# A change to a kernel

A Trainium2 kernel in raw Bass. Each change is traced through the code before it is run; then its result is given, and at the end why.

## The inputs

From the reference program:

~~~python
kernel_name = 'mk_gnn_preln_d4_gnn_r32_cd4fd2'
~~~

The reference program's inputs, by name, type and shape:

~~~text
x: float32 [3125, 64]
src: int32 [53125]
dst: int32 [53125]
edge_attr_64: float32 [53125, 64]
edge_weight: float32 [53125]
L1_gnn_W: float32 [64, 64]
L1_gnn_b: float32 [64]
L2_gnn_W_self: float32 [64, 64]
L2_gnn_W_neigh: float32 [64, 64]
L3_gnn_msg_W1: float32 [192, 128]
L3_gnn_msg_b1: float32 [128]
L3_gnn_msg_W2: float32 [128, 64]
L3_gnn_msg_b2: float32 [64]
L3_gnn_node_W1: float32 [128, 128]
L3_gnn_node_b1: float32 [128]
L3_gnn_node_W2: float32 [128, 64]
L3_gnn_node_b2: float32 [64]
L3_gnn_ln_scale: float32 [64]
L3_gnn_ln_offset: float32 [64]
~~~

## The kernel

This version passes the check below. Parts that the changes do not touch are left out, as marked.

~~~python
from contextlib import ExitStack
import concourse.bass as bass
from concourse import mybir
F32 = mybir.dt.float32
F16 = mybir.dt.float16
BF16 = mybir.dt.bfloat16
I32 = mybir.dt.int32
ALU = mybir.AluOpType
ACT = mybir.ActivationFunctionType
AX = mybir.AxisListType
N = 3125
E = 53125
D = 64
HID = 128
P = 128
NC = -(-N // P)
# ... lines 17 to 21 left out
G = 4
Q = 4
IT = T // (G * Q)
ROUNDS = -(-NC // 4)
# ... lines 26 to 34 left out
PC = NC * PW
PS = 8
# ... lines 37 to 42 left out
TK = T + KC
NOWHERE = 4000
NO_KEY = 512
GW = 42
RP = 3 * GW
SPAN = 4 * P
HIGH = -(-N // SPAN)
# ... lines 50 to 53 left out
SCALE = 1024.0
# ... lines 55 to 61 left out
IT1 = 12
NB = (T - IT1 * Q * G) // (2 * PS)
# ... lines 64 to 67 left out
SUMS1 = Q * IT1 + PS * NB
# ... lines 69 to 87 left out
GP = 125
PASS_DEG, PASS_L0, PASS_L1, PASS_L2, PASS_L3 = 0, 1, 4, 5, 6
NPASS = 7
def general_path(nc, sem, base_row, x, src, dst, edge_attr, edge_weight, w1, b1, w2s, w2n, mw1, mb1, mw2, mb2,
                 nw1, nb1, nw2, nb2, ln_scale, ln_offset, out):
    with ExitStack() as ctx:
        def sb(name, shape, dt=F32):
            return ctx.enter_context(nc.sbuf_tensor(name, shape, dt))
# ... lines 96 to 103 left out
        drel = sb("general_drel", [P, 4 * P])
        src_i = sb("general_src_i", [P, 4 * P], I32)
        wcol = sb("general_wcol", [P, 4 * P])
        ident = sb("general_ident", [P, P])
# ... lines 108 to 120 left out
        mb1_sb = sb("general_mb1_sb", [HID, 1])
        mw2_sb = sb("general_mw2_sb", [HID, D])
# ... lines 123 to 127 left out
        b1_bc = sb("general_b1_bc", [P, D])
# ... lines 129 to 139 left out
        deg = sb("general_deg", [GP, NC, 2])
# ... lines 141 to 157 left out
        hid_t = sb("general_hid_t", [HID, 2, G * P])
        msg = sb("general_msg", [P, 2, G, D])
        big = ctx.enter_context(nc.psum_tensor("general_big", [P, 4, 512], F32))
        seg = ctx.enter_context(nc.psum_tensor("general_seg", [P, 4, 512], F32))
        big_nodes = big[:, :, :].rearrange("p a b -> p (a b)")[0:GP, 0:NC * D].rearrange("p (c d) -> p c d", d=D)
        ld_edges, ld_x, ld_w = sem("ld_edges"), sem("ld_x"), sem("ld_w")
        fills = sem("fills")
        pads = sem("pads")
# ... lines 166 to 169 left out
        seg_done = [sem(f"seg_done{q}") for q in range(Q)]
# ... lines 171 to 177 left out
        hid_ready = [sem(f"hid_ready{r}") for r in range(2)]
        msg_done = [sem(f"msg_done{r}") for r in range(2)]
        msg_ready = [sem(f"msg_ready{r}") for r in range(2)]
        acc_step = sem("acc_step")
        dve_chain = sem("dve_chain")
        pool_chain = sem("pool_chain")
        acc_cleared = sem("acc_cleared")
# ... lines 185 to 188 left out
        ev = sem
# ... lines 190 to 350 left out
        def on_tensor(pe):
# ... lines 352 to 439 left out
            with pe.Fori(0, IT) as it:
                for s in range(Q + 3):
# ... lines 442 to 473 left out
                    if s >= 3:
                        q = s - 3
                        r, k = q % 2, it * 2 + q // 2
                        pe.wait_ge(msg_ready[r], 1 + k + 1)
                        pe.wait_ge(onehot_ready[q], n0 + it + 1)
                        pe.wait_ge(acc_step, Q * G - G + PASS_L3 * T + it * (Q * G) + q * G)
# ... lines 480 to 482 left out
                        op.then_inc(seg_done[q], 1)
            pe.wait_ge(acc_step, Q * G + NPASS * T)
# ... lines 485 to 499 left out
        def on_vector(dve):
            dve.sem_inc(acc_step, Q * G)
# ... lines 502 to 528 left out
            def edge_pass(n, weighted=False, acc=acc_t, rows=D, l3=False):
                with dve.Fori(0, IT) as it:
                    for q in range(Q):
                        base = it * (Q * G) + q * G
                        dve.wait_ge(seg_done[q], 1 + n * IT + it)
# ... lines 534 to 544 left out
                    for q in range(Q):
# ... lines 546 to 550 left out
                        dve.wait_ge(seg_done[q], 1 + n * IT + it + 1)
                        for j in range(G):
                            dve.wait_ge(acc_step, Q * G + n * T + base + j)
                            window = acc[:, bass.ds(nodes[j], W)]
                            dve.tensor_tensor(window, window, seg[0:rows, bank, j * W:(j + 1) * W], ALU.add).then_inc(acc_step, 1)
            dve.wait_ge(ld_edges, 9 * 16)
            dve.tensor_copy(src_t[:, :, :], raw_src[:, :, :]).then_inc(ev("src_t_ready"), 1)
            dve.tensor_tensor(drel_t[:, :, :], raw_dst[:, :, :], raw_dst[:, :, 0:1].broadcast_to([P, 4, P]), ALU.subtract).then_inc(ev("drel_t_ready"), 1)
            dve.wait_ge(ev("cols_ps"), 3)
            dve.tensor_copy(drel[:, :], big[:, 0, :]).then_inc(ev("edge_cols"), 1)
# ... lines 561 to 564 left out
            dve.tensor_copy(w2s_t[:, :], big[0:D, 3, 0:D]).then_inc(ev("w2_t"), 1)
            dve.tensor_copy(w2n_t[:, :], big[0:D, 3, D:2 * D]).then_inc(ev("w2_t"), 1)
            dve.wait_ge(ev("w2_t"), 2)
            dve.wait_ge(ld_x, 16)
            dve.wait_ge(fills, 7)
# ... lines 570 to 572 left out
            dve.wait_ge(ev("deg_ps"), 1)
# ... lines 574 to 610 left out
            for k in range(ROUNDS):
                chunks = min(4, NC - 4 * k)
                dve.wait_ge(ev("conv1_ps"), k + 1)
                dve.tensor_copy(h_t[:, 4 * k:4 * k + chunks, :],
                                seg[0:D, k % 4, 0:chunks * GP].rearrange("d (c p) -> d c p", p=GP)).then_inc(ev("conv1_t"), 1)
# ... lines 616 to 623 left out
            dve.sem_inc(ev("h_L2"), 1)
# ... lines 625 to 629 left out
            dve.wait_ge(ev("neigh_out"), 1)
# ... lines 631 to 647 left out
def dense_path(nc, sem, base_row, pair_row, x, src, dst, edge_attr, edge_weight, w1, b1, w2s, w2n, mw1, mb1, mw2, mb2,
               nw1, nb1, nw2, nb2, ln_scale, ln_offset, out):
    with ExitStack() as ctx:
        def sb(name, shape, dt=F32):
            return ctx.enter_context(nc.sbuf_tensor(name, shape, dt))
# ... lines 653 to 660 left out
        def carve(phase, n):
            at = carved[phase]
            carved[phase] = at + n
            assert at + n <= NC * AW // 2
            return a_words[:, at:at + n]
# ... lines 666 to 677 left out
        drel = sb("drel", [P, TK])
        src_i = sb("src_i", [P, TK], I32)
        wcol = sb("wcol", [P, TK])
        ident = sb("ident", [P, P])
# ... lines 682 to 685 left out
        iota_r = sb("iota_r", [P, PC], F16)
# ... lines 687 to 689 left out
        w2_t = sb("w2_t", [2 * D, D])
        b1_bc = sb("b1_bc", [P, D])
# ... lines 692 to 699 left out
        deg = sb("deg", [P, NC, 4])
# ... lines 701 to 717 left out
        nb = h_nb[:, :, 0:D]
# ... lines 719 to 735 left out
        assert keys_at // 2 + THR <= KEYS and N + GW <= NPAD <= KEYS and RP <= P
# ... lines 737 to 748 left out
        X = carve("l3", Q * G * 2 * D).rearrange("p (q j d) -> p q j d", q=Q, j=G)
        onehot3 = carve("l3", Q * G * GW).rearrange("p (q j w) -> p q j w", q=Q, j=G)
        onehot_t = carve("l3", Q * G * P // 2)[0:RP, :].bitcast(BF16).rearrange("p (q e) -> p q e", q=Q)
# ... lines 752 to 759 stand in the diff
        keys = carve("l3", NM * P // 2).bitcast(F16).rearrange("p (u e) -> p u e", u=NM)
        hot_low = carve("l3", NM * 2 * P).bitcast(F16).rearrange("p (u m e) -> p u m e", u=NM, m=4)
        chunk_of = carve("l3", NM * (HIGH + 1)).rearrange("p (u s) -> p u s", u=NM)[:, :, 0:HIGH]
        picked = carve("l3", HIGH * D).rearrange("p (s f) -> p s f", f=D)
        iota_4 = carve("l3", 4)
        y1_t = carve("l3", 4 * P)
        squares = carve("l3", D)
        mw1_se = carve("l3", HID)
# ... lines 768 to 775 stand in the diff
        nb2_bc = carve("l3", D)
        scale_bc = carve("l3", D)
        offset_bc = carve("l3", D)
# ... lines 779 to 806 left out
        big = ctx.enter_context(nc.psum_tensor("big", [P, 4, 512], F32))
        seg = ctx.enter_context(nc.psum_tensor("seg", [P, 4, 512], F32))
        big_nodes = big[:, :, :].rearrange("p a b -> p (a b)")[:, 0:NC * D].rearrange("p (c d) -> p c d", d=D)
        banks = [big[:, b, :] for b in range(4)] + [seg[:, b, :] for b in range(4)]
        ld_edges, ld_x, ld_w, ld_l3 = sem("dense_ld_edges"), sem("dense_ld_x"), sem("dense_ld_w"), sem("ld_l3")
        fills = sem("dense_fills")
        pads = sem("dense_pads")
# ... lines 814 to 821 left out
        seg_done = [sem(f"seg_done{q}") for q in range(Q)]
# ... lines 823 to 829 left out
        hid_ready = [sem(f"hid_ready{r}") for r in range(2)]
        msg_done = [sem(f"msg_done{r}") for r in range(2)]
        msg_ready = [sem(f"msg_ready{r}") for r in range(2)]
        acc_step = sem("acc_step")
# ... lines 834 to 838 left out
        ev = sem
# ... lines 840 to 857 left out
        def load_rows(eng, raw, flat):
            raw = raw.rearrange("p (c e) -> p c e", e=P)
            eng.dma_start(raw[:, 0:3, :], flat[0:3 * P * P].rearrange("(c p e) -> p c e", p=P, e=P)).then_inc(ld_edges, 16)
            eng.dma_start(raw[0:FULL - 3 * P, 3, :], flat[3 * P * P:FULL * P].rearrange("(p e) -> p e", e=P)).then_inc(ld_edges, 16)
            eng.dma_start(raw[FULL - 3 * P:T - 3 * P, 3, 0:TAIL], flat[FULL * P:E].rearrange("(p e) -> p e", p=1)).then_inc(ld_edges, 16)
        def load_edges(sp):
            sp.wait_ge(pads, 4)
            load_rows(sp, raw_dst, dst)
            load_rows(sp, raw_src, src)
            for c in range(4):
                groups = min(P // G, GROUPS - c * P // G)
                sp.dma_start(group_base[0:groups * G, c:c + 1],
                             bass.AP(dst.tensor, c * P * P, [[G * P, groups], [0, G], [1, 1]]),
                             allow_slow_non_contiguous=True).then_inc(ld_edges, 16)
            sp.dma_start(xs[:, 0:NC - 1, :], x[0:(NC - 1) * P, :].rearrange("(c p) d -> p c d", p=P)).then_inc(ld_x, 16)
            sp.wait_ge(ev("x_padded"), 1)
            sp.dma_start(xs[0:LASTN, NC - 1, :], x[(NC - 1) * P:N, :]).then_inc(ld_x, 16)
            for a, b in ((w1_sb[:, :], w1), (w2_cat[:, 0:D], w2n), (w2_cat[:, D:2 * D], w2s),
                         (b1_bc[:, :], b1.partition_broadcast(P))):
                sp.dma_start(a, b).then_inc(ld_w, 16)
        def early_done(eng):
            eng.wait_ge(ld_edges, 13 * 16)
            eng.wait_ge(bases_loaded, 8 * 16)
            eng.wait_ge(ld_x, 32)
            eng.wait_ge(ld_w, 16 * 4)
            eng.wait_ge(fills, FILLS)
        def load_bases(act):
            act.wait_ge(pads, 4)
# ... lines 886 to 895 left out
            act.wait_ge(fills, FILLS - 1)
            nc.scalar.copy(st_d[:, 0:1], ones[:, :]).then_inc(fills, 1)
        def on_sync(sp):
            for many, rows, flat in ((1, drel_16, drel_flat), (2, low_16, low_flat)):
                sp.wait_ge(ev("rows_16_ready"), many)
# ... lines 901 to 908 left out
            sp.wait_ge(ev("applied"), NB)
            sp.wait_ge(ev("spilled"), 16)
            for k in range(ROUNDS):
# ... lines 912 to 918 stand in the diff
            sp.dma_start(mw1_r, mw1[D:2 * D, :]).then_inc(ev("mw1_r_loaded"), 16)
            for a, b in ((mw1_se[0:D, :], mw1[0:D, :]), (mw1_se[D:2 * D, :], mw1[2 * D:3 * D, :]),
                         (mb1_sb, mb1.rearrange("(p a) -> p a", a=1)), (mw2_sb, mw2),
                         (nw1_ah[0:D, :], nw1[D:2 * D, :]), (nw1_ah[D:2 * D, :], nw1[0:D, :]),
# ... lines 923 to 929 stand in the diff
            def load_keys(m, tile, u):
                sp.wait_ge(senders_ready, m + 1)
                sp.dma_start(keys[:, u, :], low_flat[bass.ds(tile * P, P)].partition_broadcast(P)).then_inc(keys_loaded[u], 16)
# ... lines 933 to 936 left out
            def edge_loads(it, q, base, edges):
                sp.wait_ge(hid_done[q % 2], 1 + 2 * it + q // 2)
                if edges == G * P:
                    sp.dma_start(X[:, q, :, D:2 * D],
                                 edge_attr[bass.ds(base * P, G * P), :].rearrange("(j e) d -> e j d", e=P)).then_inc(edges_loaded[q], 16)
# ... lines 942 to 948 left out
                sp.dma_start(drel_bc[:, q, :], drel_flat[bass.ds(base * P, G * P)].partition_broadcast(RP)).then_inc(drel_loaded[q], 16)
            def node_loads(q, base):
                node = load_nodes(sp, base_row, base, 1, N - 1)[0]
                sp.dma_start(prw[:, q, :], pr_table[bass.ds(node, GW), :].rearrange("r (k h) -> (r k) h", k=3)).then_inc(prw_loaded[q], 16)
            sp.wait_ge(drel_stored, 64)
            sp.wait_ge(ev("x_cleared"), 1)
# ... lines 955 to 983 left out
        def pad_edges(pool):
            pool.memset(raw_dst[:, 3 * P:4 * P], NOWHERE).then_inc(pads, 1)
            pool.memset(raw_src[:, 3 * P:4 * P], 0).then_inc(pads, 1)
            pool.memset(raw_w[:, 3 * P:4 * P], 0.0).then_inc(pads, 1)
            pool.memset(group_base, 0)
            pool.memset(pair_base, 0)
            pool.memset(next_base, NOWHERE).then_inc(pads, 1)
            pool.memset(xs[:, NC - 1, :], 0.0).then_inc(ev("x_padded"), 1)
            pool.memset(ident[:, :], 0.0).then_inc(ev("ident_cleared"), 1)
            pool.wait_ge(ev("ident_cleared"), 1)
            pool.affine_select(out=ident[:, :], in_=ident[:, :], compare_op=ALU.not_equal, fill=1.0,
                               base=0, pattern=[[-1, P]], channel_multiplier=1).then_inc(fills, 1)
            for tile, pattern, per_partition in (
                    (starts, [[SUB, THR]], 0), (iota_p[:, :], [[1, 1]], 1), (iota_8[:, :, :], [[1, P], [0, 8]], 0),
                    (iota_43[:, :], [[1, 1]], 43), (iota_r[:, :], [[1, PC]], 0), (chunk_start[:, :], [[P, NC]], 0)):
                pool.iota(tile, pattern, base=0, channel_multiplier=per_partition,
                          allow_small_or_imprecise_dtypes=True).then_inc(fills, 1)
            pool.memset(ones[:, :], 1.0).then_inc(fills, 1)
            pool.memset(hot_l[:, 1, :, :], 0.0).then_inc(fills, 1)
        def on_gpsimd(pool):
# ... lines 1004 to 1008 left out
            def gathers(g, row, slot_free):
                pool.wait_ge(table_stored, 32 * (g + 1))
                with pool.Fori(0, (IT1, IT)[g]) as it:
                    for q in range(Q):
                        pool.wait_ge(idx_ready[q], g * IT1 + it + 1)
# ... lines 1014 to 1021 left out
            def rows_summed(it, q):
                pool.wait_ge(seg_done[q], 1 + it)
            def rows_transposed(it, q):
                pool.wait_ge(transposed[q % 2], 1 + 2 * it + q // 2)
            pool.wait_ge(ld_edges, 13 * 16)
# ... lines 1027 to 1050 left out
            def chunk_distance(c):
                firsts = load_nodes(pool, first_row, c * SUBS, SUBS, T)
                pool.wait_ge(hot_d_ready, c)
                for u in range(SUBS):
                    pool.tensor_tensor(rel[:, u * KS:(u + 1) * KS], dst_c[:, bass.ds(firsts[u], KS)],
                                       chunk_start[:, bass.ds(c, 1)].broadcast_to([P, KS]), ALU.subtract).then_inc(ev("rel_ready"), 1)
                pool.wait_ge(hot_d_used, c)
                for u in range(SUBS):
                    pool.tensor_copy(w_near[:, u * KS:(u + 1) * KS, :], w_parts[:, bass.ds(firsts[u], KS), :]).then_inc(ev("w_near_ready"), 1)
            chunk_distance(0)
# ... lines 1061 to 1070 stand in the diff
            peeled = NODES_LAG
            def one_step(it, s, first, last):
                for lag, f in stages:
                    if first <= s - lag < last:
                        f(it + (s - lag) // Q, (s - lag) % Q)
            for s in range(peeled * Q):
                one_step(0, s, 0, GROUPS)
            with eng.Fori(peeled, IT) as it:
                for s in range(Q):
                    one_step(it, s, -longest, Q)
            for s in range(longest):
                one_step(IT, s, -longest, 0)
                between(s)
        def nodes_done(it, q, at):
            return q == at and not (isinstance(it, int) and it < NODES_LAG)
        def copy_idx(it, q):
            nc.scalar.copy(idx[:, q, :], src_i[:, bass.ds(it * (Q * G) + q * G, G)]).then_inc(idx_ready[q], 1)
        def on_scalar(act):
            for free in x_t_ready + hid_ready + msg_ready:
                act.sem_inc(free, 1)
            act.sem_inc(window_kept, 4)
            act.wait_ge(ld_edges, 13 * 16)
            nc.scalar.copy(dst_t, raw_dst).then_inc(ev("dst_t_ready"), 1)
            act.wait_ge(ev("drel_t_ready"), 1)
            nc.scalar.copy(drel_16, drel_t).then_inc(ev("rows_16_ready"), 1)
# ... lines 1096 to 1098 left out
            act.wait_ge(ev("src_low_ready"), 1)
            nc.scalar.copy(low_16, src_low).then_inc(ev("rows_16_ready"), 1)
# ... lines 1101 to 1104 left out
            nc.scalar.copy(w2_t[:, :], banks[7][:, 0:D]).then_inc(ev("edge_cols"), 1)
# ... lines 1106 to 1108 left out
            def keep_windows(it, degrees):
                bases = load_nodes(act, pair_row, it * PS, PS, N - 1)
                for k in range(PS):
                    act.wait_ge(window_built, it * PS + (PS + 1 + k))
                    act.wait_ge(window_kept, it * PS + (k + 4))
                    nc.scalar.copy(A[:, :, bass.ds(bases[k], PW)],
                                   big[:, k % 4, 0:PC].rearrange("p (s d) -> p s d", d=PW)).then_inc(window_kept, 1)
                    if degrees and k == PS - 2:
                        act.wait_ge(hot_d_used, it)
                        nc.scalar.copy(deg[:, bass.ds(it - 1, 1), :], seg[:, 0:1, 0:4]).then_inc(ev("deg_kept"), 1)
# ... lines 1119 to 1123 left out
            def copy_turned2(k):
                n = min(4, NC - 4 * k) * P
                act.wait_ge(ev("h_ps_L2"), k + 1)
# ... lines 1127 to 1136 stand in the diff
                    act.wait_ge(ev("sums_ps"), n * ROUNDS + k + 1)
                    if n * ROUNDS + k >= 2:
                        act.wait_ge(ev("sums_nodes"), n * ROUNDS + k - 1)
                    nc.scalar.activation(sums_t[:, k % 2, 0:cols], seg[:, 2 + k % 2, 0:cols], ACT.Copy,
                                         scale=1.0 / SCALE).then_inc(ev("sums_t"), 1)
# ... lines 1142 to 1148 left out
            for k in range(ROUNDS):
                n = min(4, NC - 4 * k) * P
                act.wait_ge(ev("conv1_ps"), k + 1)
                nc.scalar.copy(acc_t[:, 4 * k * P:4 * k * P + n], seg[0:D, k % 2, 0:n]).then_inc(ev("conv1_t"), 1)
            def next_idx1(it, q):
                act.wait_ge(seg_done[q], 1 + it)
# ... lines 1155 to 1170 left out
            for q in range(Q):
                act.wait_ge(seg_done[q], 1 + IT1)
# ... lines 1173 to 1177 left out
            def copy_h(k):
                n = min(4, NC - 4 * k) * P
                act.wait_ge(ev("h_ps_L3"), k + 1)
                nc.scalar.copy(acc_mem[:, 4 * k * P:4 * k * P + n], seg[:, k % 4, 0:n]).then_inc(ev("h_t_L3"), 1)
# ... lines 1182 to 1192 left out
                copy_h(k)
            pr_high(3)
            for k in range(ROUNDS):
# ... lines 1196 to 1203 stand in the diff
                act.wait_ge(transposed[q % 2], 1 + 2 * it + q // 2)
                copy_idx(it, q)
            def copy_rows(it, q):
                r, k = q % 2, it * 2 + q // 2
                act.wait_ge(transposed[r], k + 3)
                act.wait_ge(hid_done[r], k + 2)
                nc.scalar.copy(x_t[:, r, :], big[:, r, :]).then_inc(x_t_ready[r], 1)
# ... lines 1211 to 1224 stand in the diff
            for free in seg_done + hid_done + msg_done:
                pe.sem_inc(free, 1)
            for free in hid_done:
# ... lines 1228 to 1232 left out
            pe.wait_ge(fills, FILLS)
            def turn_rows0(b, t, name):
                pe.wait_ge(ev(name + "_ready"), 1)
                for c in range(4):
                    op = nc.tensor.transpose(banks[b][:, c * P:(c + 1) * P], t[:, c * P:(c + 1) * P], ident[:, :])
# ... lines 1238 to 1251 left out
            pe.wait_ge(ld_w, 16 * 4)
            pe.wait_ge(ev("ranges_ready"), 1)
            nc.tensor.transpose(banks[7][:, 0:D], w2_cat[:, :], ident[0:D, 0:D]).then_inc(ev("w2_ps"), 1)
# ... lines 1255 to 1282 left out
            def turn2(k):
# ... lines 1284 to 1288 left out
                op.then_inc(ev("h_ps_L2"), 1)
# ... lines 1290 to 1295 left out
            def dense_sums(n):
# ... lines 1297 to 1300 left out
                def turn_round(k):
                    pe.wait_ge(ev("sums_t"), n * ROUNDS + k + 1)
                    if n == 3 and k >= 4:
                        pe.wait_ge(ev("rows2_read"), k - 3)
# ... lines 1305 to 1363 left out
            def apply_block(b, buf, q, early):
                if q == 0:
                    pe.wait_ge(window_kept, (b + ITB) * PS + (PS + 4))
                    pe.wait_ge(acc_step, sums_added((b + 1) * Q))
# ... lines 1368 to 1374 left out
            def group_sums(g):
# ... lines 1376 to 1378 left out
                if g >= 2:
                    pe.wait_ge(acc_step, sums_added(sum_step(g - 2) + ADD_LAG) + 1)
                for j in range(G):
                    op = nc.tensor.matmul(seg[0:D, q % 2, 0:GW], row1(q, j), onehot1[q][:, j, :],
                                          start=(j == 0), stop=(j == G - 1))
                op.then_inc(seg_done[q], 1)
# ... lines 1385 to 1391 left out
            for q in range(Q):
                apply_block(NB - 1, (NB - 1) % 2, q, False)
                if q == 1:
                    pe.wait_ge(acc_step, Q + SUMS1 - PS)
                    conv1_late(0, (9, 10, SIDE + 9, SIDE + 10, 11))
            pe.wait_ge(acc_step, Q + SUMS1)
            conv1_late(1, range(SIDE + 11, NC))
            dense_sums(3)
            for k in range(ROUNDS - 2, ROUNDS):
# ... lines 1401 to 1407 stand in the diff
                for k in ks:
                    if k >= 4:
                        pe.wait_ge(ev("h_t_L3"), k - 3)
                    for c in range(4 * k, min(4 * k + 4, NC)):
                        op = nc.tensor.transpose(seg[:, k % 4, (c % 4) * P:(c % 4 + 1) * P], h_nb[:, c, :], ident[:, :])
                    op.then_inc(ev("h_ps_L3"), 1)
                for k in ks:
# ... lines 1415 to 1417 left out
                    else:
                        pe.wait_ge(ev("rows2_read"), min(k + 4, ROUNDS - 1))
                    for c in range(4 * k, min(4 * k + 4, NC)):
# ... lines 1421 to 1427 stand in the diff
                u = MADE.index(q)
                pe.wait_ge(senders_ready, it * NM + (u + NM + 1))
                pe.wait_ge(rows_chosen, it * NM + (u + 1))
# ... lines 1431 to 1440 left out
            def node_hidden(it, q):
# ... lines 1442 to 1444 left out
                pe.wait_ge(acc_step, it * Q + (Q + SUMS1 - 2 * Q))
                pe.wait_ge(ev("node_weights_ready"), 1)
                nc.tensor.matmul(made[:, 0:P], nw1_ah, acc_mem[:, bass.ds(it * P - NODES_LAG * P, P)],
                                 start=True, stop=True).then_inc(ev("y1_ps"), 1)
            def turn_rows(it, q):
                r, k = q % 2, it * 2 + q // 2
                if q in MADE:
                    pe.wait_ge(gathered[q], it * (16 * G - 16) + (16 * G * IT1 + 16 * G - 16))
                    pe.wait_ge(rows_chosen, it * NM + (MADE.index(q) + 2))
                else:
                    pe.wait_ge(gathered[q], (it + (IT1 + 1)) * (16 * G))
                pe.wait_ge(edges_loaded[q], (it + 1) * 16)
                pe.wait_ge(x_t_ready[r], k + 1)
                for j in range(G):
                    op = nc.tensor.transpose(big[:, r, j * P:(j + 1) * P], X[:, q, j, :], ident[:, :])
                op.then_inc(transposed[r], 1)
            def hidden_sums(it, q):
                r, k = q % 2, it * 2 + q // 2
                pe.wait_ge(x_t_ready[r], k + 2)
                pe.wait_ge(hid_ready[r], k + 1)
                pe.wait_ge(onehot_t_ready[q], it + 1)
                pe.wait_ge(prw_loaded[q], (it + 1) * 16)
# ... lines 1467 to 1491 stand in the diff
            pe.wait_ge(ev("y1_ready"), last.start + 1)
            for c in range(4):
                op = nc.tensor.matmul(big[:, 0, c * D:(c + 1) * D], y1_t[:, c * P:(c + 1) * P], nw2_sb, start=True, stop=True)
            op.then_inc(ev("y1_used"), 1)
        def on_vector(dve):
            dve.sem_inc(acc_step, Q)
# ... lines 1498 to 1504 left out
            def per_feature(v):
                return v.rearrange("p (a d) -> p a d", a=1).broadcast_to([P, NC, D])
# ... lines 1507 to 1522 left out
            def weighted_hots1(it, q):
                dve.wait_ge(seg_done[q], it + 1)
                for j in range(G):
                    t = it * (Q * G) + (q * G + j)
                    op = dve.tensor_scalar(onehot1[q][:, j, :], iota_r[:, 0:GW], drel[:, bass.ds(t, 1)], wcol[:, bass.ds(t, 1)],
# ... lines 1528 to 1536 stand in the diff
                dve.wait_ge(seg_done[q], it + (2 + n * IT1))
                dve.wait_ge(acc_step, steps_done)
                window = acc_t[:, bass.ds(node, GW)]
                dve.tensor_tensor(window, window, sums, ALU.add).then_inc(acc_step, 1)
            def weighted_lanes(b, h):
                it = b + ITB
                tiles = bass.ds(b * (2 * PS) + (T1 + 8 * h), 8)
# ... lines 1544 to 1546 left out
                for m, part in enumerate((mantissa_hi, mantissa_lo)):
                    op = dve.tensor_tensor(hot_l1[:, h, m, :, :], lanes1,
                                           part[:, tiles].rearrange("p (a k) -> p a k", a=1).broadcast_to([P, P, 8]), ALU.mult)
                op.then_inc(lanes_ready, 1)
            def weighted_hots(b, q):
                it = b + ITB
                for k in (2 * q, 2 * q + 1):
                    dve.wait_ge(window_built, it * PS + (k + 5))
                    for j in range(2):
                        t = b * (2 * PS) + (T1 + 2 * k + j)
                        op = dve.tensor_scalar(hot_r1[:, 2 * (k % 4) + j, :], iota_r[:, :], key_r[:, bass.ds(t, 1)],
                                               scale1[:, bass.ds(t, 1)], ALU.is_equal, ALU.mult)
                    op.then_inc(hot_r_ready, 1)
            def add_pairs(b, buf, half, steps_done):
                nodes = load_nodes(dve, pair_row, b * PS + (T1 // 2 + 4 * half), 4, N - 1)
                dve.wait_ge(ev("applied"), b + 1)
                for i in range(4):
                    k = 4 * half + i
                    dve.wait_ge(acc_step, steps_done + i)
                    window = acc_t[:, bass.ds(nodes[i], PW)]
                    dve.tensor_tensor(window, window, seg[0:D, 2 + buf, k * PW:(k + 1) * PW], ALU.add).then_inc(acc_step, 1)
            def early_nodes(b, buf):
# ... lines 1569 to 1577 left out
                bias = b1_bc.rearrange("p (a d) -> p a d", a=1).broadcast_to([P, 2, D])
# ... lines 1579 to 1603 left out
            def senders(it, q):
# ... lines 1605 to 1617 left out
            def node_step(it, j, op):
                op.then_inc(ev("node_steps"), 1)
                dve.wait_ge(ev("node_steps"), it * NODE_STEPS + (j - NODES_LAG * NODE_STEPS))
            def node_norm(it, q):
# ... lines 1622 to 1624 left out
                node_step(it, 3, dve.tensor_reduce(st_c[:, bass.ds(it - NODES_LAG, 1)], squares, AX.X, ALU.add))
                node_step(it, 4, dve.tensor_tensor(node_of(nb, it), node_of(nb, it), one_node(scale_bc), ALU.mult))
                node_step(it, 5, dve.tensor_tensor(node_of(xs, it), node_of(xs, it), node_of(hs, it), ALU.add))
                node_step(it, 6, dve.tensor_tensor(node_of(xs, it), node_of(xs, it), one_node(offset_bc), ALU.add))
            def choose_rows(it, q):
# ... lines 1630 to 1634 left out
                dve.tensor_scalar(chunk_of[:, u, :], iota_r[:, 0:HIGH], src_high[:, bass.ds(t, 1)], None, ALU.is_equal).then_inc(ev("chunk_found"), 1)
                dve.wait_ge(ev("chunk_found"), m + 1)
                dve.wait_ge(rows_made, m + (NM + 1))
                dve.tensor_tensor(picked, made.rearrange("p (s f) -> p s f", f=D),
                                  chunk_of[:, u, :].rearrange("p (s a) -> p s a", a=1).broadcast_to([P, HIGH, D]), ALU.mult).then_inc(ev("picked"), 1)
                dve.wait_ge(ev("picked"), m + 1)
                dve.wait_ge(transposed[q % 2], 1 + 2 * it + q // 2)
                op = dve.tensor_reduce(X[:, q, 2, 0:D], picked.rearrange("p s f -> p f s"), AX.X, ALU.add)
                if nodes_done(it, q, 1):
                    op = node_step(it, 1, dve.tensor_tensor(node_of(nb, it), node_rows.rearrange("p (a d) -> p a d", a=1), one_node(nb2_bc), ALU.add))
                    dve.sem_inc(rows_chosen, 1)
# ... lines 1646 to 1656 stand in the diff
                dve.tensor_scalar(onehot_t[:, q, :], drel_bc[:, q, :], row_of[0:RP, 0:1], None, ALU.is_equal).then_inc(onehot_t_ready[q], 1)
            dve.wait_ge(ld_edges, 13 * 16)
            dve.wait_ge(bases_loaded, 8 * 16)
            dve.wait_ge(fills, FILLS)
            def rows_of(v):
                return v.rearrange("p (c e) -> p c e", e=P)
            def per_tile(v):
                return v.rearrange("p (c a) -> p c a", a=1).broadcast_to([P, 4, P])
# ... lines 1665 to 1671 left out
            dve.tensor_scalar(src_low, raw_src, SPAN - 1, None, ALU.bitwise_and).then_inc(ev("src_low_ready"), 1)
# ... lines 1673 to 1676 left out
            dve.wait_ge(ld_x, 32)
# ... lines 1678 to 1692 left out
            def window_hots(it, degrees):
                for h in range(2):
                    dve.wait_ge(window_built, it * PS + (5 + 4 * h))
                    same_as(hot_l[:, h, :, :], key_l[:, bass.ds(it * (2 * PS) + 8 * h, 8)], P, 8)
                    same_as(hot_b[:, h, :, :], key_b[:, bass.ds(it * PS + 4 * h, 4)], NC, 4).then_inc(lanes_ready, 1)
# ... lines 1698 to 1851 left out
            def third_norm(k):
                cols = slice(4 * k, min(4 * k + 4, NC))
                dve.wait_ge(ev("turn2_used"), k + 1)
                dve.tensor_tensor(xs[:, cols, :], xs[:, cols, :], round_rows(k)[:, 0:cols.stop - cols.start, :], ALU.add).then_inc(ev("rows2_read"), 1)
                dve.wait_ge(ev("rows2_read"), k + 1)
# ... lines 1857 to 1880 left out
            dve.sem_inc(ev("h_parts_ready"), 1)
            link(dve.tensor_scalar(src_high.bitcast(I32), src_i[:, 0:T], 9, None, ALU.logical_shift_right))
            link(dve.tensor_copy(src_high, src_high.bitcast(I32)))
            for k in range(ROUNDS + 1):
# ... lines 1885 to 1888 left out
                if k:
                    cols = slice(4 * k - 4, min(4 * k, NC))
                    dve.wait_ge(ev("pr_middle"), k)
# ... lines 1892 to 1898 stand in the diff
                invsqrt(st_b[:, cols], st_a[:, cols], st_d[:, cols])
            def scaled_out(part):
                cols = OUTS[part]
                link(dve.tensor_tensor(nb[:, cols, :], nb[:, cols, :], per_node(st_b)[:, cols, :], ALU.mult))
                dve.tensor_tensor(xs[:, cols, :], xs[:, cols, :], nb[:, cols, :], ALU.add).then_inc(ev("out_ready"), 1)
            def last_nodes(v):
                return v.rearrange("p (a d) -> p a d", a=1).broadcast_to([P, 4, D])
# ... lines 1906 to 1911 left out
                    link(dve.tensor_tensor(xs[:, cols, :], xs[:, cols, :], last_nodes(offset_bc), ALU.add))
            for weights, many in ((nw2_sb, HID), (nb2_bc, P)):
                link(dve.tensor_reduce(st_a[0:many, 0:1], weights, AX.X, ALU.add))
# ... lines 1915 to 1922 stand in the diff
            cols = OUTS[1]
            dve.wait_ge(ev("y1_used"), 1)
            link(dve.tensor_tensor(nb[:, cols, :], big[:, 0, 0:4 * D].rearrange("p (c d) -> p c d", d=D), last_nodes(nb2_bc), ALU.add))
            link(dve.tensor_tensor(cur[:, cols, :], nb[:, cols, :], nb[:, cols, :], ALU.mult))
            link(dve.tensor_reduce(st_c[:, cols], cur[:, cols, :], AX.X, ALU.add))
            link(dve.tensor_tensor(nb[:, cols, :], nb[:, cols, :], last_nodes(scale_bc), ALU.mult))
            last_norm(1)
            scaled_out(1)
# ... lines 1931 to 1938 stand in the diff
        sems = {}
        def sem(name):
            if name not in sems:
# ... lines 1942 to 1994 left out
        def _(dve):
# ... lines 1996 to 2010 left out
            dve.tensor_scalar(same[:, 0, T - 1:T], base_row[:, T1 - G:T1 - G + 1], PW - 0.5 - (SIDE * P - GW), None, ALU.add).then_inc(base_steps, 1)
            dve.wait_ge(base_steps, 12)
            dve.tensor_scalar(same[:, 0, :], same[:, 0, :], PW - 0.5, None, ALU.is_gt).then_inc(base_steps, 1)
            dve.tensor_scalar(same[:, 3, :], same[:, 3, :], GW - 0.5, None, ALU.is_gt).then_inc(base_steps, 1)
# ... lines 2015 to 2043 left out
~~~

## The check

Each version is built for the chip and then run in the instruction-level simulator with its race detector on. The run must end, and the outputs must be finite and agree with the reference within bounds. A version can fail by a data race, a semaphore race, a deadlock, NaN or inf, wrong values, a read of memory that it has not written, or a refusal by the build. The simulator fills memory that was never written with NaN and refuses most reads of bytes that still belong to an earlier tile.

## Change 1, to the kernel above

~~~diff
--- before.py
+++ after.py
@@ -752,8 +752,9 @@
         drel_bc = carve("l3", Q * G * P // 2)[0:RP, :].bitcast(F16).rearrange("p (q e) -> p q e", q=Q)
         prw = carve("l3", Q * HID // 2)[0:RP, :].bitcast(BF16).rearrange("p (q h) -> p q h", q=Q)
         x_t = carve("l3", 2 * G * P).rearrange("p (r e) -> p r e", r=2)
-        hid_t = carve("l3", 2 * G * P).rearrange("p (r e) -> p r e", r=2)
-        msg = carve("l3", Q * G * D).rearrange("p (q j d) -> p q j d", q=Q, j=G)
+        hid_t = carve("l3", Q * G * P).rearrange("p (q e) -> p q e", q=Q)
+        msg_t = carve("l3", G * P)
+        msg = carve("l3", Q * G * D).rearrange("p (h j r d) -> p h j r d", h=Q // 2, j=G, r=2)
         pr_parts = carve("l3", NC * 3 * HID // 2).bitcast(BF16).rearrange("p (c k h) -> p c k h", k=3, h=HID)
         pr_rest = carve("l3", NC * HID).rearrange("p (c h) -> p c h", h=HID)
         h_parts = carve("l3", NC * D).bitcast(F16).rearrange("p (k c f) -> p k c f", k=2, f=D)
@@ -768,8 +769,7 @@
         mw1_r = carve("l3", HID)[D:2 * D, :]
         mb1_sb = carve("l3", 1)
         mw2_sb = carve("l3", D)
-        mb2_bc = carve("l3", G * D)
-        mb2_below = carve("l3", G * D)
+        mb2_sb = carve("l3", 1)
         nw1_ah = carve("l3", HID)
         nb1_sb = carve("l3", 1)
         nw2_sb = carve("l3", D)
@@ -912,7 +912,6 @@
                 cols = slice(4 * k * P, min(4 * (k + 1) * P, WIDE))
                 sp.dma_start(A[:, SS:NC, cols], spill[:, :, cols]).then_inc(ev(f"reloaded{k}"), 16)
             sp.wait_ge(ev("parts_ready"), len(PIECES) + 2 * ROUNDS + 3)
-            sp.dma_start(b1_bc[:, :], mb2.partition_broadcast(P)).then_inc(ev("ld_b2"), 16)
             sp.wait_ge(table_ready, 3)
             sp.dma_start(table_nodes[:, HALVES[0], :], hs[:, HALVES[0], :]).then_inc(table_stored, 16)
             sp.wait_ge(ev("adjacency_over"), 1)
@@ -923,7 +922,7 @@
                          (nb1_sb, nb1.rearrange("(p a) -> p a", a=1)), (nw2_sb, nw2),
                          (nb2_bc, nb2.partition_broadcast(P)),
                          (scale_bc, ln_scale.partition_broadcast(P)), (offset_bc, ln_offset.partition_broadcast(P)),
-                         *((mb2_bc[:, j * D:(j + 1) * D], mb2.partition_broadcast(P)) for j in range(G))):
+                         *((mb2_sb[r * D:(r + 1) * D, :], mb2.rearrange("(p a) -> p a", a=1)) for r in range(2))):
                 sp.dma_start(a, b).then_inc(ld_l3, 16)
             sp.wait_ge(table_ready, 4)
             sp.dma_start(table_nodes[:, HALVES[1], :], hs[:, HALVES[1], :]).then_inc(table_stored, 16)
@@ -1061,10 +1060,17 @@
             with pool.Fori(1, NC) as c:
                 chunk_distance(c)
             gathers(0, row1, rows_summed)
+            def clear_sums(k):
+                pool.wait_ge(ev("h_ps_L2"), k + 1)
+                pool.memset(nb[:, 4 * k:min(4 * k + 4, NC), :], 0.0).then_inc(ev("sums_cleared"), 1)
+            for k in range(4):
+                clear_sums(k)
             pool.wait_ge(ev("adjacency_over"), 1)
             pool.memset(X[:, Q - 1, :, :], 0.0).then_inc(ev("x_cleared"), 1)
             pool.iota(iota_4, [[P, 4]], base=0, channel_multiplier=1, allow_small_or_imprecise_dtypes=True).then_inc(ev("chooser_ready"), 1)
             pool.wait_ge(ev("x_cleared"), 1)
+            for k in range(4, ROUNDS):
+                clear_sums(k)
             gathers(1, lambda q, j: X[:, q, j, 0:D], rows_transposed)
         def steps(eng, stages, between=lambda s: None):
             longest = max(lag for lag, _ in stages)
@@ -1127,10 +1133,6 @@
                 if k >= 2:
                     act.wait_ge(ev("turn2_used"), k - 1)
                 nc.scalar.copy(turn2_ring[:, k % 2, 0:n], seg[:, k % 2, 0:n]).then_inc(ev("h_t_L2"), 1)
-                act.wait_ge(ev("ld_b2"), 16)
-                for c in range(4 * k, min(4 * k + 4, NC)):
-                    op = nc.scalar.activation(nb[:, c, :], b1_bc[:, :], ACT.Copy, scale=deg[:, c, 0:1])
-                op.then_inc(ev("mb2_counted"), 1)
             def copy_sums(n):
                 for k in range(ROUNDS):
                     cols = min(4 * P, WIDE - 4 * k * P)
@@ -1196,8 +1198,7 @@
                 pr_middle(k)
                 if k + 4 < ROUNDS:
                     pr_high(k + 4)
-            act.wait_ge(ld_l3, 15 * 16)
-            nc.scalar.activation(mb2_below, mb2_bc, ACT.Copy, scale=-1.0).then_inc(ev("mb2_ready"), 1)
+            act.wait_ge(ld_l3, 13 * 16)
             def next_idx(it, q):
                 if isinstance(it, int) and it == 0:
                     return
@@ -1211,14 +1212,21 @@
             def hidden(it, q):
                 r, k = q % 2, it * 2 + q // 2
                 act.wait_ge(hid_done[r], k + 3)
-                act.wait_ge(msg_done[r], k + 1)
-                nc.scalar.activation(hid_t[:, r, :], big[:, 2 + r, :], ACT.Relu, bias=mb1_sb).then_inc(hid_ready[r], 1)
+                act.wait_ge(msg_done[0], k)
+                nc.scalar.activation(hid_t[:, q, :], big[:, 2 + r, :], ACT.Relu, bias=mb1_sb).then_inc(hid_ready[r], 1)
+            def message_relu(it, q):
+                if q % 2 == 0:
+                    return
+                k = it * 2 + q // 2
+                act.wait_ge(msg_done[0], k + 2)
+                act.wait_ge(msg_done[1], k + 1)
+                nc.scalar.activation(msg_t, seg[:, 2, :], ACT.Relu, bias=mb2_sb).then_inc(msg_ready[0], 1)
             def node_relu(it, q):
                 if not nodes_done(it, q, 0):
                     return
                 act.wait_ge(ev("y1_ps"), it + (1 - NODES_LAG))
                 nc.scalar.activation(y1_t[:, 0:P], made[:, 0:P], ACT.Relu, bias=nb1_sb).then_inc(ev("y1_ready"), 1)
-            steps(act, [(0, next_idx), (2, node_relu), (3, copy_rows), (4, hidden)])
+            steps(act, [(0, next_idx), (2, node_relu), (3, copy_rows), (4, hidden), (5, message_relu)])
             act.wait_ge(ev("y1_ps"), OUTS[1].start + 1)
             nc.scalar.activation(y1_t[:, :], seg[:, 0, 0:4 * P], ACT.Relu, bias=nb1_sb).then_inc(ev("y1_ready"), 1)
         def on_tensor(pe):
@@ -1401,7 +1409,7 @@
                 turn2(k)
             for k in range(ROUNDS - 2, ROUNDS):
                 weigh2(k)
-            pe.wait_ge(ev("mb2_counted"), ROUNDS)
+            pe.wait_ge(ev("sums_cleared"), ROUNDS)
             pe.wait_ge(ev("mw1_r_loaded"), 16)
             for half, ks in enumerate((range(0, 3), range(3, ROUNDS))):
                 pe.wait_ge(ev("h_L3"), half + 1)
@@ -1421,7 +1429,7 @@
                         op = nc.tensor.matmul(big[:, k % 4, (c % 4) * HID:(c % 4 + 1) * HID], h_t[:, c * P:(c + 1) * P], mw1_r, start=True, stop=True)
                     op.then_inc(ev("pr_ps"), 1)
             pe.wait_ge(ev("pr_copied"), ROUNDS)
-            pe.wait_ge(ld_l3, 15 * 16)
+            pe.wait_ge(ld_l3, 13 * 16)
             def make_rows(it, q):
                 if q not in MADE:
                     return
@@ -1467,25 +1475,40 @@
                 nc.tensor.matmul(big[:, 2 + r, :], mw1_se, x_t[:, r, :], start=True, stop=False)
                 nc.tensor.matmul(big[:, 2 + r, :], prw[:, q, :], onehot_t[:, q, :], start=False, stop=True).then_inc(hid_done[r], 1)
             def message_sums(it, q):
-                r, k = q % 2, it * 2 + q // 2
-                pe.wait_ge(hid_ready[r], k + 2)
-                pe.wait_ge(msg_ready[r], k + 1)
+                if q % 2 == 0:
+                    return
+                k = it * 2 + q // 2
+                pe.wait_ge(hid_ready[0], k + 2)
+                pe.wait_ge(hid_ready[1], k + 2)
+                pe.wait_ge(msg_ready[0], k + 1)
+                for r in range(2):
+                    op = nc.tensor.matmul(seg[r * D:(r + 1) * D, 2, :], mw2_sb, hid_t[:, q - 1 + r, :], start=True, stop=True)
+                op.then_inc(msg_done[0], 1)
+            def turn_messages(it, q):
+                if q % 2 == 0:
+                    return
+                k = it * 2 + q // 2
+                pe.wait_ge(msg_ready[0], k + 2)
+                pe.wait_ge(msg_ready[1], k + 1)
                 for j in range(G):
-                    op = nc.tensor.matmul(seg[:, 2 + r, j * D:(j + 1) * D], hid_t[:, r, j * P:(j + 1) * P],
-                                          mw2_sb, start=True, stop=True)
-                op.then_inc(msg_done[r], 1)
+                    op = nc.tensor.transpose(seg[:, 3, j * P:(j + 1) * P], msg_t[:, j * P:(j + 1) * P], ident[:, :])
+                op.then_inc(msg_done[1], 1)
             def window_sums(it, q):
-                r, k = q % 2, it * 2 + q // 2
-                pe.wait_ge(msg_ready[r], k + 2)
+                if q % 2 == 0:
+                    return
+                k, h = it * 2 + q // 2, q // 2
+                pe.wait_ge(msg_ready[1], k + 2)
                 pe.wait_ge(onehot_ready[q], it + (IT1 + 1))
-                pe.wait_ge(acc_step, it * Q + (Q + SUMS1 + q - 1))
+                pe.wait_ge(acc_step, it * Q + (Q + SUMS1 + q - 3))
                 for j in range(G):
-                    op = nc.tensor.matmul(seg[r * D:(r + 1) * D, 0, 0:GW], msg[:, q, j, :], onehot3[:, q, j, :],
-                                          start=(j == 0), stop=(j == G - 1))
-                op.then_inc(seg_done[q], 1)
+                    for r in range(2):
+                        op = nc.tensor.matmul(seg[r * D:(r + 1) * D, 0, h * GW:(h + 1) * GW], msg[:, h, j, r, :], onehot3[:, q - 1 + r, j, :],
+                                              start=(j == 0), stop=(j == G - 1))
+                        if j == G - 1:
+                            op.then_inc(seg_done[q - 1 + r], 1)
             pe.wait_ge(ev("h_parts_ready"), 1)
             pe.wait_ge(ev("chooser_ready"), 1)
-            steps(pe, [(0, make_rows), (1, turn_rows), (0, node_hidden), (2, hidden_sums), (3, message_sums), (5, window_sums)])
+            steps(pe, [(0, make_rows), (1, turn_rows), (0, node_hidden), (6, window_sums), (2, hidden_sums), (4, turn_messages), (3, message_sums)])
             pe.wait_ge(acc_step, Q + SUMS1 + GROUPS)
             last = OUTS[1]
             nc.tensor.matmul(seg[:, 0, 0:4 * P], nw1_ah, acc_mem[:, last.start * P:last.stop * P], start=True, stop=True).then_inc(ev("y1_ps"), 1)
@@ -1528,9 +1551,13 @@
                                            ALU.is_equal, ALU.mult)
                 op.then_inc(onehot_ready[q], 1)
             def plain_hots(it, q):
-                dve.wait_ge(seg_done[q], it + (1 + IT1))
-                dve.tensor_tensor(onehot3[:, q, :, :], iota_r[:, 0:GW].rearrange("p (a w) -> p a w", a=1).broadcast_to([P, G, GW]),
-                                  drel[:, bass.ds(it * (Q * G) + q * G, G)].rearrange("p (j a) -> p j a", a=1).broadcast_to([P, G, GW]),
+                if q % 2 == 0:
+                    return
+                for r in range(2):
+                    dve.wait_ge(seg_done[q - 1 + r], it + (1 + IT1))
+                dve.tensor_tensor(onehot3[:, q - 1:q + 1, :, :].rearrange("p q j w -> p (q j) w"),
+                                  iota_r[:, 0:GW].rearrange("p (a w) -> p a w", a=1).broadcast_to([P, 2 * G, GW]),
+                                  drel[:, bass.ds(it * (Q * G) + (q - 1) * G, 2 * G)].rearrange("p (j a) -> p j a", a=1).broadcast_to([P, 2 * G, GW]),
                                   ALU.is_equal).then_inc(onehot_ready[q], 1)
             def add_window(n, sums, it, q, steps_done):
                 node = load_nodes(dve, base_row, it * (Q * G) + q * G, 1, N - 1)[0]
@@ -1646,11 +1673,19 @@
                 else:
                     op.then_inc(rows_chosen, 1)
             def message(it, q):
-                r, k = q % 2, it * 2 + q // 2
-                dve.wait_ge(msg_done[r], k + 2)
+                if q % 2 == 0:
+                    return
+                k, h = it * 2 + q // 2, q // 2
+                dve.wait_ge(msg_done[1], k + 2)
+                dve.wait_ge(seg_done[q - 1], it + (1 + IT1))
                 dve.wait_ge(seg_done[q], it + (1 + IT1))
-                dve.tensor_tensor(msg[:, q, :, :], seg[:, 2 + r, 0:G * D].rearrange("p (j d) -> p j d", d=D),
-                                  mb2_below.rearrange("p (j d) -> p j d", d=D), ALU.max).then_inc(msg_ready[r], 1)
+                dve.tensor_copy(msg[:, h, :, :, :].rearrange("p j r d -> p (j r d)"), seg[:, 3, :]).then_inc(msg_ready[1], 1)
+            def add_windows(it, q):
+                if q % 2 == 0:
+                    return
+                h = q // 2
+                for r in range(2):
+                    add_window(1, seg[r * D:(r + 1) * D, 0, h * GW:(h + 1) * GW], it, q - 1 + r, it * Q + (Q + SUMS1 + q - 1 + r))
             def receivers(it, q):
                 dve.wait_ge(hid_done[q % 2], 1 + 2 * it + q // 2)
                 dve.wait_ge(drel_loaded[q], (it + 1) * 16)
@@ -1892,7 +1927,7 @@
                     link(dve.tensor_tensor(pr_parts[:, cols, 2, :], pr_rest[:, cols, :], pr_parts[:, cols, 1, :], ALU.subtract))
             dve.sem_inc(ev("pr_ready"), 1)
             dve.wait_ge(ev("chooser_ready"), 1)
-            dve.wait_ge(ev("mb2_ready"), 1)
+            dve.wait_ge(ld_l3, 13 * 16)
             def last_norm(part):
                 cols = OUTS[part]
                 link(dve.tensor_scalar(st_a[:, cols], st_c[:, cols], 1.0 / D, EPS, ALU.mult, ALU.add))
@@ -1915,8 +1950,8 @@
                 link(dve.tensor_scalar(st_c[0:many, 0:1], st_a[0:many, 0:1], 1.0 / D, None, ALU.mult))
                 link(dve.tensor_scalar(weights, weights, st_c[0:many, 0:1], None, ALU.subtract))
             dve.sem_inc(ev("node_weights_ready"), 1)
-            steps(dve, [(1, receivers), (4, message), (0, senders), (2, plain_hots), (0, node_norm),
-                        (7, lambda it, q: add_window(1, seg[q % 2 * D:(q % 2 + 1) * D, 0, 0:GW], it, q, it * Q + (Q + SUMS1 + q))),
+            steps(dve, [(1, receivers), (5, message), (0, senders), (4, plain_hots), (0, node_norm),
+                        (7, add_windows),
                         (0, choose_rows)],
                   between)
             scaled_out(0)
@@ -1931,8 +1966,8 @@
         return {'chunk_start': chunk_start, 'load_edges': load_edges, 'load_bases': load_bases, 'pad_edges': pad_edges, 'early_done': early_done, 'sync': on_sync, 'gpsimd': on_gpsimd, 'scalar': on_scalar, 'tensor': on_tensor, 'vector': on_vector}
 SHARED = {"sum_ps2": "early_steps", "ow_ready0": "pr_high", "ow_ready1": "pr_middle", "ow_ready2": "keys_loaded0", "ow_ready3": "keys_loaded1",
           "rstd_in": "senders_ready", "rstd_out": "rows_made", "self_out": "rows_chosen", "self_kept": "chunk_found",
-          "neigh_out": "h_parts_ready", "acc_cleared": "rows2_read", "deg_ps": "chooser_ready", "pads": "mb2_counted",
-          "w2_t": "mb2_ready", "sum_ps0": "node_weights_ready", "sum_ps1": "node_steps", "ld_w": "picked", "fills": "rows_16_ready", "h_L2": "src_low_ready", "ld_x": "x_cleared", "ld_edges": "ld_b2"}
+          "neigh_out": "h_parts_ready", "acc_cleared": "rows2_read", "deg_ps": "chooser_ready", "pads": "sums_cleared",
+          "sum_ps0": "node_weights_ready", "sum_ps1": "node_steps", "ld_w": "picked", "fills": "rows_16_ready", "h_L2": "src_low_ready", "ld_x": "x_cleared"}
 def build(nc, *args):
     dst = args[2]
     with ExitStack() as ctx:
~~~

### Trace

1. The diff, in order.
- Carves: hid_t goes from 2 to 4 slots, msg_t [P, 512] is new, msg becomes [h, j, r, d], and mb2_bc and mb2_below become mb2_sb [P, 1].
- Sync: the ld_b2 DMA goes; ld_l3 carries two mb2_sb halves in place of four copies.
- Pool: clear_sums(k) zeroes nb and increments sums_cleared.
- Scalar: the count-times-bias write into nb goes; ld_l3 wait 13*16; hidden writes slot q; message_relu is new.
- Tensor: message_sums fills seg bank 2 in two halves, turn_messages fills bank 3, and window_sums fills bank 0 at columns h*GW. The stage order and lags change.
- Vector: plain_hots and message work in pairs; add_windows is new.
- SHARED: names change.

2. ld_l3. The loop now has mw1_se twice, mb1, mw2, nw1_ah twice, nb1, nw2, nb2, scale and offset, which is 11, plus 2 halves of mb2_sb: 13. Both halves, partitions 0:64 and 64:128, are written before `act.wait_ge(ld_l3, 13 * 16)` passes. The DVE wait on mb2_ready is replaced by the same count. This closes.

3. Meaning. Messages used to be max(x, -b), with degree*b placed in nb beforehand. They are now Relu(x + b), so nb must start at zero. clear_sums waits for h_ps_L2 k+1, the point the removed Scalar write also waited for. PE waits `sums_cleared, ROUNDS`: rounds 0..3 plus 4..6 make 7. Pool passes adjacency_over in between. PE's next wait, mw1_r_loaded, also stands behind a Sync wait on adjacency_over. The increment itself is left out; the printed order shows no cycle.

4. Could hid_t slots be overwritten early? msg_done[0] starts at 1, and message_sums of pair k makes it k+2. Slot q is reused two pairs later; `act.wait_ge(msg_done[0], k)` means pair k-2 is done. For k=0 and 1 the initial 1 suffices. For k=51 the wait is 51, met by pair 49. This is exact.

5. Bank 2: message_sums waits msg_ready[0] >= k+1, so relu k-1 has read the bank. The two matmuls have K=128, M=64, N=512, with outputs at partitions 0 and 64. msg_t: relu waits msg_done[1] >= k+1, so turn k-1 has read it. Bank 3: turn_messages waits msg_ready[1] >= k+1, so copy k-1 has read it. The transpose gives column j*128 + r*64 + d, and msg[:, h] flattened is (j r d), 512 each. Order and shapes agree.

6. msg[:, h] and onehot3 are reused one `it` later. Both writers wait seg_done[q-1] and seg_done[q] at it+1+IT1, which are the window sums of it-1. The onehot write is [P, 8, 42] from drel columns it*16+(q-1)*4, eight of them. Only odd q increments onehot_ready, and only odd q is waited on. This closes.

7. Deadlock by steps, g odd. message_sums(g) is at PE step g+3 and needs hidden(g), ACT step g+4, which needs hidden_sums(g+1 at most) by PE step g+3. In that PE step hidden_sums stands before message_sums. turn_messages(g), PE g+4, needs relu at ACT g+5, whose hidden(g+1) needs PE g+3. message(g) is DVE g+5; window_sums(g) is PE g+6; add_windows(g) is DVE g+7. No cycle appears.

8. Is bank 0 safe between PE and DVE? window_sums(g) writes seg[0:128, 0, h*GW:(h+1)*GW], all four quadrants. add_windows(g-2) reads the same bank 0 and the same quadrants at the other h. The old form wrote one half of the partitions, and the one group allowed outstanding sat in the other half. The Trainium skill's PSUM page says two engines on one bank and quadrant collide even at disjoint columns, and that the guard must go by bank × quadrant. The guard is `pe.wait_ge(acc_step, it * Q + (Q + SUMS1 + q - 3))`. For q=3 it asks for it*4 adds, that is groups up to it*4-1. The preceding pair, it*4 and it*4+1, may still be unadded. For q=1 the previous trip's last two groups may be.

9. Does another wait order them? msg_ready[1] >= k+2 comes from message(g) at DVE step g+5. In the DVE list message stands before add_windows, and add_windows(g-2) is also at step g-2+7 = g+5. So that wait passes before the add. plain_hots(g) is DVE step g+4, earlier still.

10. In the loop, PE step g+6 begins with make_rows(g+6), which also waits on rows_chosen; choose_rows(g+5), last in DVE step g+5, stands behind add_windows(g-2). MADE is left out; choose_rows tests q == 1, which suggests 1 is in it, and g+6 is odd. So the loop may be ordered by that path for some or all pairs.

11. The tail has no such path. T=416, IT=26, GROUPS=104. After the loop `one_step(IT, s, -longest, 0)` drops the lag-0 stages, so no make_rows runs. Take g=101 (it=25, q=1). window_sums is at PE step 107 and asks for 98 adds, groups 0..97. add_windows(99), groups 98 and 99, is at DVE step 106, just behind message(101). Take g=103: PE step 109 asks for 100 adds, while groups 100 and 101 are added at DVE step 108 behind message(103). PE steps 106 to 109 hold only window_sums, turn_messages and message_sums, and their waits are on msg_ready, hid_ready and onehot_ready, none following those adds. PE can write bank 0 while DVE reads it.

12. Timing: message(103) finishing frees PE at once, and DVE goes straight to add_window(100), whose seg_done is already met. The two overlap closely, on the same bank and quadrants.

13. Space: l3 grows by 1024+512-511 = 1025 words per partition; AW and NM are left out, so the total cannot be formed. SHARED drops two aliases as the two dense names vanish, so the semaphore count is unchanged.

14. Weighing: handshakes, layout and counts close, except bank 0. There the loosened acc_step count separates columns but not the bank, and the last two pairs have no other order. The forecast is a PSUM bank conflict between window_sums and add_windows. What remains doubtful is whether the detector counts disjoint columns of a bank.

Verdict before the run: it fails with a data race (chance of passing: 40 in 100).

### Result

The version failed with a data race.

~~~text
PsumBankConflict: PSUM bank conflict (core 0): PE WRITE(seg) and the earlier DVE READ(seg) both use PSUM bank 4, partitions 0-31, and nothing orders them: the earlier instruction is DVE instruction #1757 and engine PE is only synchronized with DVE instructions through #1756.
Prior Instruction I-11085 : DVE TensorTensor out=[dt.float32@acc_mem_set:R[DVE_tmp_11088][[3896, 64], [1, 42]]] in=[dt.float32@acc_mem_set:R[DVE_tmp_11088][[3896, 64], [1, 42]], dt.float32@seg_set:[[2048, 64], [1, 42]]] op=AluOpType.add  update:S[acc_step]++1
Current Instruction I-5978 :  PE Matmult wait:S[acc_step]>=164 out=[dt.float32@seg_set+42:[[2048, 64], [1, 42]]] in=[dt.float32@A_set+2384:[[39300, 128], [1, 42]], dt.float32@A_set+9120:[[39300, 128], [1, 64]]] start_tensor_calc=True stop_tensor_calc=False tile_size=(128, 64) tile_position=(0, 0) 
~~~

## Trying a fix

Steps 8 and 9 found it. PE's wait for 164 is q=3, it=0, with no add required, and its output seg_set+42 is h=1. DVE #1757 is the h=0 add reading partitions 0-63; PE knows DVE only through #1756. Restoring `q - 1` counts the preceding pair.

~~~diff
--- before.py
+++ after.py
@@ -1500,5 +1500,5 @@
                 pe.wait_ge(msg_ready[1], k + 2)
                 pe.wait_ge(onehot_ready[q], it + (IT1 + 1))
-                pe.wait_ge(acc_step, it * Q + (Q + SUMS1 + q - 3))
+                pe.wait_ge(acc_step, it * Q + (Q + SUMS1 + q - 1))
                 for j in range(G):
                     for r in range(2):
~~~

For q=1 the wait covers every group through it*4-1, for q=3 every group through it*4+1, so both reads of the preceding pair finish before bank 0 is written, in the tail too. The new wait at PE step g+6 needs DVE step g+5, whose printed waits need earlier PE steps, so a deadlock is unlikely. No space or semaphore is added. Later faults that the early stop hid remain the main risk. Chance of passing: 84 in 100.

The patched version passed the check.

The run confirms that with `q - 1` no data race, deadlock or wrong value is left in the simulator; the version was not run on a chip. The patch cures the fault and gives up only the overlap of window sums with the preceding pair's adds, keeping the paired layout. "with no add required" is too broad: 164 is Q + SUMS1, so the 160 earlier adds are required, and none of this layer's.

## Why change 1 failed

The rule is in the Trainium skill's PSUM page: guard by bank × quadrant, since a TensorE write against a VectorE access collides even at disjoint columns. By that page, such an overlap on a chip raises an error, and the colliding reader mostly gets wrong data (not run).

Before the change the same `q - 1` left at most the preceding group unadded, and that group lay in the other half of the partitions.

The trace in hindsight. The forecast was right. Steps 8 and 9 decided it, and both hold: the count leaves the preceding pair open, and `msg_ready[1]` does not close it. Step 10 guessed from the left-out MADE that another path might order "some or all pairs"; the result shows that the access at `it` = 0, `q` = 3 is not ordered. Steps 11 and 12 looked for the fault later than it was met, though their tail arithmetic holds (262 and 264 mean 98 and 100 adds). Step 14's doubt about disjoint columns is settled: the detector reports the bank. The patched version passed with the count tightened by two.

To carry over. When a change packs results for different groups into columns of one PSUM bank, check that the waits before a write by one engine together cover the earlier accesses by the other engines to that bank and quadrant, not only to the columns being rewritten. One wait that covers them is enough.
